# A change to a kernel

A Trainium2 kernel in raw Bass. Each change is traced through the code before it is run; then its result is given, and at the end why.

## The inputs

From the reference program:

~~~python
kernel_name = 'mk_seq_postln_d1_jaxref_r8_0e5d3e'
~~~

The reference program's inputs, by name, type and shape:

~~~text
L0_attn_x: float32 [4, 512, 128]
L0_attn_wq: float32 [128, 128]
L0_attn_wk: float32 [128, 128]
L0_attn_wv: float32 [128, 128]
L0_attn_wgq: float32 [128, 64]
L0_attn_wgk: float32 [128, 64]
L0_attn_wgv: float32 [128, 64]
L0_attn_r_out_w: float32 [64, 128]
L0_attn_gate_local_w: float32 [16, 8]
L0_attn_gate_remote_w: float32 [16, 8]
L0_attn_w_out: float32 [128, 128]
L0_ffn_W1: float32 [8, 128, 512]
L0_ffn_b1: float32 [8, 512]
L0_ffn_W2: float32 [8, 512, 128]
L0_ffn_b2: float32 [8, 128]
~~~

## The kernel

This version passes the check below. Parts that the changes do not touch are left out, as marked.

~~~python
from contextlib import ExitStack
import concourse.bass as bass
from concourse import mybir
ALU = mybir.AluOpType
ACT = mybir.ActivationFunctionType
AX = mybir.AxisListType
F32 = mybir.dt.float32
BF16 = mybir.dt.bfloat16
I32 = mybir.dt.int32
U32 = mybir.dt.uint32
P = 128
NEG = -1.0e30
ROUND = 12582912.0
def bass_windowed_latent_attention_hash_moe(
    nc, x, wq, wk, wv, wgq, wgk, wgv, r_out_w, gate_l, gate_r, w_out, W1, b1, W2, b2, out, seg,
):
    NB, S, D = x.shape
    H, HD = gate_l.shape
    LD = wgq.shape[1]
    LH = LD // HD
    W = 32
    NL = 64
    CH = S // NL
    LB = P // CH
    GO = 2 * P
    VG = W * 2 + 2 * 16
    E, _, F = W1.shape
    FC = F // P
    KT_ = S // P
    T = NB * KT_
    BLK = P // W
    HP = H // 2
    LP = LH // 2
    PW = 2 * HD + 2
    SCALE = float(HD) ** -0.5
    EPS = 1e-5
    SEG = seg.shape[0] // E
    XW = D + 1
    EARLY = T - KT_
    FULL = (EARLY * P - E * (P - 1) + P - 1) // P
    HEAD = FULL - 1
    WR = 3
    TS = 40
    GT = P // TS
    TT = -(-E // GT)
    LAST = (T * P + E * (P - TS - 1)) // P
    NT2 = LAST - FULL
    ENTRIES = NT2 + 1
    SLOTS = LAST + 1
    ORDER = [1, 2, 3, 0, 4, 5, 6, 7]
    with ExitStack() as ctx:
        def sb(name, shape, dt=F32):
            return ctx.enter_context(nc.sbuf_tensor(name, shape, dt))
        def bank(name, dt=F32):
            return ctx.enter_context(nc.psum_tensor(name, [P, 512], dt))
        def sem(name):
            return ctx.enter_context(nc.semaphore(name))
        x_tok = sb("x_tok", [P, T, D])
# ... lines 59 to 75 left out
        KT = sb("KT", [P, 2, S])
        QT = sb("QT", [P, 2, S])
# ... lines 78 to 80 left out
        GQT = sb("GQT", [P, 2, S])
# ... lines 82 to 107 left out
        before = sb("before", [P, P], BF16)
# ... lines 109 to 123 left out
        Z = E
# ... lines 125 to 140 left out
        table = sb("table", [1, ENTRIES, 4], I32)
        bound_table = sb("bound_table", [1, 2], I32)
        w1_s = sb("w1_s", [P, E + 1, F])
        w2_s = sb("w2_s", [P, E + 1, FC, D])
# ... lines 145 to 152 left out
        w1f = sb("w1f", [P, WR, 2, F])
        w1a, w1b, w2a, w2b = (sb(n, [P, F]) for n in ("w1a", "w1b", "w2a", "w2b"))
        xs = sb("xs", [P, D])
        xsT = sb("xsT", [P, P])
        ha = sb("ha", [P, FC, P])
        hb = sb("hb", [P, FC, P])
        hc = sb("hc", [P, FC, P])
        xb = sb("xb", [P, D])
# ... lines 161 to 167 left out
        xt = sb("xt", [P, TT, XW])
        xTt = sb("xTt", [P, E, TS])
        ysT = sb("ysT", [P, E, TS])
        y2t = sb("y2t", [P, TT, D])
        st2t = sb("st2t", [P, TT, 6])
        mv2t = sb("mv2t", [P, TT, 2])
        rstd2t = sb("rstd2t", [P, TT])
        yot = sb("yot", [P, TT, D])
        bS = [ctx.enter_context(nc.psum_tensor(f"bS{j}", [P, 1024], F32)) for j in range(2)]
        own = [bS[j][:].rearrange("p (z c) -> p z c", c=256)[:, 0:4:3, :] for j in range(2)]
        bT = bank("bT")
        bV = bank("bV")
        bJ = bank("bJ")
        bL = bank("bL")
        rT, rM, aT, wO = (bL[:, i * P:(i + 1) * P] for i in range(4))
        bA, bB, bX, bY = bS[0][:, 0:512], bS[0][:, 512:1024], bS[1][:, 0:512], bV
        slot_sum = [bS[1][:, 512:1024], bV, bT]
        slot_turn = [bJ, bT, bS[1][:, 512:1024]]
        slot_back = [bJ, bL, bJ]
        slot_hidden = [(ha, bA), (hb, bB), (hc, bX)]
        x_in = [sem(f"x_in{b}") for b in range(NB)]
        wk_in, wq_in, wgq_in, wg_in, wv_in, wo_in, g_in = (
            sem(n) for n in ("wk_in", "wq_in", "wgq_in", "wg_in", "wv_in", "wo_in", "g_in"))
        gmat_ok = sem("gmat_ok")
        ident_ok = sem("ident_ok")
        spare_ok = sem("spare_ok")
        heads_ok = sem("heads_ok")
        masks_ok = sem("masks_ok")
        vconst_ok = sem("vconst_ok")
        pj_ready = sem("pj_ready")
        pj_free = sem("pj_free")
# ... lines 199 to 232 left out
        full_ok = sem("full_ok")
# ... lines 234 to 238 left out
        first_in = sem("first_in")
        half_down = sem("half_down")
        w2a_ok = sem("w2a_ok")
        w2b_ok = sem("w2b_ok")
        xb_ok = sem("xb_ok")
        w1a_ok = sem("w1a_ok")
        w1b_ok = sem("w1b_ok")
        tail_in = [sem(f"tail_in{t}") for t in range(TT)]
        tail_up = sem("tail_up")
        tail_out = sem("tail_out")
# ... lines 249 to 263 left out
        table_ok = sem("table_ok")
# ... lines 265 to 274 left out
        up_b = sem("up_b")
        relu = sem("relu")
        relu_b = sem("relu_b")
        down = sem("down")
# ... lines 279 to 290 left out
        def behind_latent(t):
            b, k = divmod(t, KT_)
            return {0: [("xT", b + 1)], 1: [("Q", b + 1)]}.get(k, []) if b + 1 < NB else []
        def behind_remote(t):
            b, k = divmod(t, KT_)
            u = [("G", b + 1)] if k == 2 and b + 1 < NB else []
            if k == 1 and 2 <= b < NB:
                u.append(("R", b - 2))
            return u
        def behind_weighing(t):
            b, k = divmod(t, KT_)
            u = {0: [("K", b + 1)], 1: [("GQ", b + 1)]}.get(k, []) if b + 1 < NB else []
            if t == 2:
                u.append(("B", 0))
            return u
        def others(t):
            return behind_latent(t) + behind_remote(t) + behind_weighing(t)
# ... lines 308 to 310 left out
        for use in (first_uses + early_uses + [("V", 0)] + others(0)
                    + [u for t in range(1, T + 3) for u in [("R", NB - 2)] * (t == T - 1) + [("V", t)] * (t < T) + others(t)]):
            pj[use] = len(pj)
        early_bank = {("WT", 0): bS[0][:, 0:512], ("WG", 0): bS[0][:, 512:1024], ("K", 0): bT, ("Q", 0): bS[1][:, 0:512], ("GQ", 0): bV, ("G", 0): bL}
        block = ctx.enter_context(nc.Block())
        def load_table(eng, tab, entries, ready, most, least=0):
            eng.wait_ge(ready, 1)
            return [eng.value_load(tab[0:1, i:i + 1], min_val=least, max_val=most) for i in entries]
        rows1, experts1 = table1[:, 0, :], table1[:, 1, :]
        def load_bound(eng):
            return load_table(eng, bound_table, [0], table_ok, LAST, FULL + 1)[0]
        def entry_of(k):
            return nc.s_assert_within(k - FULL, 0, NT2 - 1,
                                      skip_runtime_bounds_check_because="the loop ends at the table's last entry")
        def first_expert(eng, name):
            kept_expert = eng.alloc_register(name)
            eng.reg_mov(kept_expert, load_table(eng, table[:, 0, :], [1], table_ok, E - 1)[0])
            return kept_expert
        def load_next(eng, k):
            at = entry_of(k)
            return eng.value_load(table[0:1, bass.ds(at, 1), 2:3].rearrange("a n c -> a (n c)"),
                                  min_val=0, max_val=E - 1)
        def groups_of(t):
            return range(t * GT, min((t + 1) * GT, E))
        def expand(eng, dst, src, mask, n):
            return eng.tensor_tensor(
                dst, src.unsqueeze(1).to_broadcast([src.shape[0], n, src.shape[1]]),
                mask.unsqueeze(2).to_broadcast([src.shape[0], n, src.shape[1]]), ALU.mult)
        @block.sync
        def _(sp):
            xr = x.rearrange("b (k p) d -> b p k d", p=P)
            def load_x(b):
                sp.dma_start(x_tok[:, b * KT_:(b + 1) * KT_, :], xr[b]).then_inc(x_in[b], 16)
# ... lines 344 to 356 left out
            for t in range(T):
# ... lines 358 to 363 left out
                if t >= T - E - 4:
                    e = t - (T - E - 4)
                    if e <= E:
                        sp.dma_start(w1_s[:, e, :], W1[e % E]).then_inc(f_in, 16)
                        sp.dma_start(w2_s[:, e, :, :], W2[e % E].rearrange("(c p) d -> p c d", p=P)).then_inc(f_in, 16)
            def load_full_weights(j):
                if j >= WR:
                    sp.wait_ge(up_b, j - WR + 1)
                for s in range(2):
                    sp.dma_start(w1f[:, j % WR, s, :].unsqueeze(1),
                                 W1[bass.ds((experts[j] + s) % E, 1)].rearrange("e p f -> p e f")).then_inc(w1f_in[j % WR], 16)
            rows, experts = [], []
            for j in range(FULL):
                rows += load_table(sp, rows1, [j], full_ok, E * SEG - P)
                if j == 0:
                    experts += load_table(sp, experts1, [j], full_ok, E - 1)
                    load_full_weights(j)
                    sp.wait_ge(scattered, 16 * EARLY)
                sp.dma_start(xrow[:, j * XW:(j + 1) * XW], seg[bass.ds(rows[j], P), :]).then_inc(full_in[j], 16)
                if 1 <= j + 1 < WR:
                    experts += load_table(sp, experts1, [j + 1], full_ok, E - 1)
                    load_full_weights(j + 1)
            for j in range(WR, FULL):
                experts += load_table(sp, experts1, [j], full_ok, E - 1)
                load_full_weights(j)
            sp.sem_inc(tile_in, 16 * FULL)
            sp.sem_inc(kept, 16 * FULL)
            def load_tile(k, row):
                sp.wait_ge(kept, k * 16)
                sp.wait_ge(xT_up, k)
                sp.dma_start(xs[:], seg[bass.ds(row, P), 0:D]).then_inc(tile_in, 16)
                sp.dma_start(xrow[:, bass.ds(k * XW, XW)], seg[bass.ds(row, P), :]).then_inc(kept, 16)
            tail = load_table(sp, tail_table, range(E), tails_ok, E * SEG - TS)
            last = load_bound(sp)
            e = load_table(sp, table[:, 0, :], [1], table_ok, E - 1)[0]
            for s, w1_to, w2_to in ((0, w1a, w2a), (1, w1b, w2b)):
                a = (e + s) % E
                sp.dma_start(w1_to[:].unsqueeze(1),
                             W1[bass.ds(a, 1)].rearrange("e p f -> p e f")).then_inc(first_in, 16)
                sp.dma_start(w2_to[:].rearrange("p (c d) -> p c d", c=FC),
                             W2[bass.ds(a, 1)].rearrange("e (c p) d -> p (e c) d", p=P)).then_inc(first_in, 16)
            sp.wait_ge(scattered_late, 16 * KT_)
            for g in range(E):
                h = (g % GT) * TS
                sp.dma_start(xt[h:h + TS, g // GT, :], seg[bass.ds(tail[g], TS), :]).then_inc(tail_in[g // GT], 16)
            with sp.Fori(FULL, last) as k:
                at = entry_of(k)
                load_tile(k, sp.value_load(table[0:1, bass.ds(at, 1), 0:1].rearrange("a n c -> a (n c)"),
                                           min_val=0, max_val=E * SEG - P))
            sp.wait_ge(xT_up, last)
            sp.dma_start(xs[:], seg[(E - 1) * SEG:(E - 1) * SEG + P, 0:D]).then_inc(tile_in, 16)
        @block.gpsimd
        def _(pool):
            count = [0]
            def link(ins):
                count[0] += 1
                ins.then_inc(pool_step, 1)
                pool.wait_ge(pool_step, count[0])
            def keep(v, base, pattern, mult, fill=0.0):
                link(nc.gpsimd.affine_select(out=v, in_=v, compare_op=ALU.is_ge, fill=fill, base=base,
                                             pattern=pattern, channel_multiplier=mult))
            link(nc.gpsimd.memset(ident[:], 0.0))
            nc.gpsimd.affine_select(out=ident[:], in_=ident[:], compare_op=ALU.not_equal, fill=1.0, base=0,
                                    pattern=[[-1, P]], channel_multiplier=1).then_inc(ident_ok, 1)
# ... lines 428 to 444 left out
            def latent_constants():
                link(nc.gpsimd.memset(headmask[:], 1.0 / CH))
                keep(headmask[:], 0, [[-LB, LH], [0, HD]], 1)
                keep(headmask[:], LB - 1, [[LB, LH], [0, HD]], -1)
            def negated_identity():
                link(nc.gpsimd.memset(minus[:], 0.0))
                nc.gpsimd.affine_select(out=minus[:], in_=minus[:], compare_op=ALU.not_equal, fill=-1.0, base=0,
                                        pattern=[[-1, P]], channel_multiplier=1).then_inc(minus_ok, 1)
            def latent_counts():
                link(nc.gpsimd.tensor_scalar(
                    GVx[:, :, :, :, 2 * HD:].rearrange("p q m a c -> p (q m) a c"),
                    headmask[:].rearrange("p (a c d) -> p a c d", c=2, d=HD)[:, :, :, 0].unsqueeze(1).to_broadcast(
                        [P, 2 * KT_, LP, 2]), float(CH), None, ALU.mult))
# ... lines 458 to 477 left out
            def slot_shares():
                link(nc.gpsimd.memset(share[:], 0.0))
                for i, first in enumerate((0, 1, 1 - E)):
                    ins = nc.gpsimd.affine_select(out=share[:], in_=share[:], compare_op=ALU.not_equal, fill=1.0,
                                                  base=first, pattern=[[1, E], [0, TS]], channel_multiplier=-1)
                    if i < 2:
                        link(ins)
                    else:
                        ins.then_inc(share_ok, 1)
            def gate_columns():
                pool.wait_ge(g_in, 32)
                for q in range(2):
                    nc.gpsimd.tensor_scalar(gmat[:, q * H:(q + 1) * H], blk16[:], gcol[:, q:q + 1], None,
                                            ALU.mult).then_inc(gmat_ok, 1)
            def expand_k(t):
                b, k = divmod(t, KT_)
                if k == 0:
                    pool.wait_ge(pj_free, pj[("K", b)] + 1)
                expand(nc.gpsimd, Kx[:, b % 2, :, W + k * P:W + (k + 1) * P], KT[:, b % 2, k * P:(k + 1) * P],
                       slot4[:], 4).then_inc(kx_done, 1)
# ... lines 498 to 513 left out
            def layernorm(t):
                q = t % 2
                pool.wait_ge(stats, t + 1)
                link(nc.gpsimd.tensor_scalar(rstd[:, q, :], mv[:, q, 1:2], EPS, None, ALU.add))
                ins = nc.gpsimd.tensor_tensor(rstd[:, q, :], rstd[:, q, :], half[:, 0:1], ALU.pow)
                if t == T - 1:
                    ins.then_inc(rstd_ok, 1)
                    return
                link(ins)
                nc.gpsimd.tensor_scalar(x1[:, t, 0:D], y[:, q, :], mv[:, q, 0:1], rstd[:, q, :],
                                        ALU.subtract, ALU.mult).then_inc(ln_done, 1)
            def scatter(c, rows, done):
                pool.wait_ge(placed, c + 1)
                if c == 0:
                    pool.wait_ge(padded, 16)
                for t in rows:
                    pool.wait_ge(ln_done, t + 1)
                    nc.gpsimd.indirect_dma_start(seg, bass.IndirectOffsetOnAxis(ap=pos[:, t:t + 1], axis=0),
                                                 x1[:, t, :], None).then_inc(done, 16)
            latent_constants()
            gate_columns()
# ... lines 535 to 564 left out
            def deviation(k):
                s = min(k, FULL - 1) if isinstance(k, int) else FULL - 1
                pool.wait_ge(bn2, k + 1)
                nc.gpsimd.tensor_tensor(rstd2[:, s:s + 1], mv2[:, s, 1:2], half[:, 1:2], ALU.add).then_inc(rs_eps, 1)
                pool.wait_ge(rs_eps, k + 1)
                nc.gpsimd.tensor_tensor(rstd2[:, s:s + 1], rstd2[:, s:s + 1], half[:, 0:1], ALU.pow).then_inc(rs_ok, 1)
            def store(k, at):
                pool.wait_ge(out_in, k * 16)
                nc.gpsimd.tensor_copy(idx[:], at.bitcast(U32)).then_inc(idx_ok, 1)
                pool.wait_ge(table_ok, 1)
                pool.wait_ge(idx_ok, k + 1)
                pool.wait_ge(yo_ok, k + 1)
                nc.gpsimd.indirect_dma_start(
                    rows_out, bass.IndirectOffsetOnAxis(ap=idx[:], axis=0), yo[:, FULL - 1, :], None,
                    bounds_check=T * P - 1, oob_is_err=False).then_inc(out_in, 16)
# ... lines 580 to 597 left out
            def tail_deviation(t):
                pool.wait_ge(tail_bn2, t + 1)
                n = len(groups_of(t)) * TS
                nc.gpsimd.tensor_tensor(rstd2t[0:n, t:t + 1], mv2t[0:n, t, 1:2], half[0:n, 1:2], ALU.add).then_inc(tail_eps, 1)
                pool.wait_ge(tail_eps, t + 1)
                nc.gpsimd.tensor_tensor(rstd2t[0:n, t:t + 1], rstd2t[0:n, t:t + 1], half[0:n, 0:1],
                                        ALU.pow).then_inc(tail_rs, 1)
            def tail_store(t):
                n = len(groups_of(t)) * TS
                pool.wait_ge(tail_in[t], 16 * len(groups_of(t)))
                pool.wait_ge(tail_yo, t + 1)
                nc.gpsimd.indirect_dma_start(
                    rows_out, bass.IndirectOffsetOnAxis(ap=xt[0:n, t, D:XW].bitcast(U32), axis=0), yot[0:n, t, :], None,
                    bounds_check=T * P - 1, oob_is_err=False).then_inc(tail_stored, 16)
# ... lines 612 to 617 left out
            tail_store(2)
            pool.wait_ge(table_ok, 1)
            pool.wait_ge(out_in, last * 16)
            pool.wait_ge(tail_stored, 16 * TT)
        @block.scalar
        def _(act):
# ... lines 624 to 669 left out
            def exp(t, j):
# ... lines 671 to 678 left out
                if j < 2:
                    nc.scalar.activation(Pr[:, t % 2, j, :].rearrange("p (z c) -> p z c", z=2), own[j], ACT.Exp,
                                         scale=SCALE).then_inc(exped[j], 1)
                else:
                    n = (k + 1) * P
                    nc.scalar.activation(Pr[:, t % 2, 2, 0:n], bS[0][:, 256:256 + n], ACT.Exp,
                                         scale=SCALE).then_inc(exped[2], 1)
            def turned_copy(t, j):
                u = 3 * t + j
                act.wait_ge(turned, u + 1)
                if t >= 1:
                    act.wait_ge(pv_done, u - 2)
                m = 4 if j < 2 else t % KT_ + 1
                nc.scalar.copy(PTs[:, j, 0:m, :],
                               bT[:, 0:m * P].rearrange("p (c q) -> p c q", c=m)).then_inc(turned_out, 1)
            act.wait_ge(ident_ok, 1)
            nc.scalar.activation(warm[:], ident[0:1, 0:1], ACT.Exp)
            act.wait_ge(vconst_ok, 1)
            for use in first_uses + early_uses:
                take(use)
            def relus(dst, src, k, sem_up, bias_of, n, begin=0):
                act.wait_ge(sem_up, k + 1)
                for c in range(begin, n):
                    nc.scalar.activation(dst[:, c, :], src[:, c * P:(c + 1) * P], ACT.Relu,
                                         bias=bias_of(c)).then_inc(relu, 1)
            def columns_copy(k):
                act.wait_ge(xT_up, k + 1)
                nc.scalar.copy(xsT[:], bX[:, 0:P]).then_inc(xT_out, 1)
            for t in range(T + 3):
                if t >= 3:
                    act.wait_ge(attT_up, t - 2)
                    nc.scalar.copy(attT[:], aT).then_inc(attT_out, 1)
                for j in range(2):
                    if 1 <= t <= T:
                        turned_copy(t - 1, j)
                if t == T - 1:
                    take(("R", NB - 2))
                if t < T:
                    take(("V", t))
                if 2 <= t < T + 2:
                    act.wait_ge(remT_up, t - 1)
                    nc.scalar.copy(remT[:], rT).then_inc(remT_out, 1)
                if t == T + 1:
                    for s in (w1a_ok, w1b_ok, w2a_ok, w2b_ok):
                        act.sem_inc(s, FULL + 1)
                    act.sem_inc(half_down, FULL)
                    experts = load_table(act, experts1, [0, 1], full_ok, E - 1)
                if 1 <= t <= T:
                    turned_copy(t - 1, 2)
                if t < T:
                    exp(t, 0)
                for use in behind_latent(t):
                    take(use)
                if t < T:
                    exp(t, 2)
                    exp(t, 1)
                for use in behind_remote(t) + behind_weighing(t):
                    take(use)
            columns_copy(0)
            act.wait_ge(b1c_ok, 1)
            def bias_of(e):
                return lambda c: b1c[:, bass.ds(e * FC + c, 1)]
            def bias_at(e):
                return lambda c: b1c[:, e * FC + c:e * FC + c + 1]
            relus(ha, bA, 0, up_a, bias_of(experts[0]), FC)
            for j in range(FULL):
                if j + 1 < FULL:
                    columns_copy(j + 1)
                    relus(hb, bB, j, up_b, bias_of(experts[j] + 1), FC)
                    if j + 2 < FULL:
                        experts += load_table(act, experts1, [j + 2], full_ok, E - 1)
                    relus(ha, bA, j + 1, up_a, bias_of(experts[j + 1]), FC)
                    act.wait_ge(down, j + 1)
                    nc.scalar.copy(fsum[:, j, :], bY[:, 0:D]).then_inc(f_out, 1)
            relus(hb, bB, HEAD, up_b, bias_of(experts[HEAD] + 1), FC // 2)
            columns_copy(FULL)
            relus(hb, bB, HEAD, up_b, bias_of(experts[HEAD] + 1), FC, FC // 2)
            for t in range(TT):
                n = len(groups_of(t))
                act.wait_ge(tail_up, t + 1)
                nc.scalar.copy(xTt[:, t * GT:t * GT + n, :],
                               slot_turn[t][:, 0:n * TS].rearrange("p (g r) -> p g r", g=n)).then_inc(tail_out, 1)
            act.wait_ge(down, FULL)
            nc.scalar.copy(fsum[:, HEAD, :], bY[:, 0:D]).then_inc(f_out, 1)
            w1v = w1_s[:].rearrange("p e f -> p (e f)")
            w2v = w2_s[:].rearrange("p e c d -> p (e c d)")
            last = load_bound(act)
            act.wait_ge(f_in, 32 * (E + 1))
            kept_expert = first_expert(act, "act_expert")
            with act.Fori(FULL, last) as k:
                e = act.snap(kept_expert, min_val=0, max_val=E - 1)
                act.wait_ge(up_a, k + 1)
                act.wait_ge(full_ok, 1)
                for c in range(FC):
                    nc.scalar.activation(ha[:, c, :], bA[:, c * P:(c + 1) * P], ACT.Relu,
                                         bias=bias_of(e)(c)).then_inc(relu, 1)
                after = load_next(act, k)
                act.reg_mov(kept_expert, after)
                act.wait_ge(full_ok, 1)
                nc.scalar.copy(w1a[:], w1v[:, bass.ds(after * F, F)]).then_inc(w1a_ok, 1)
                act.wait_ge(up_b, k + 1)
                act.wait_ge(full_ok, 1)
                nc.scalar.copy(w1b[:], w1v[:, bass.ds(after * F + F, F)]).then_inc(w1b_ok, 1)
                act.wait_ge(half_down, k + 1)
                act.wait_ge(full_ok, 1)
                nc.scalar.copy(w2a[:], w2v[:, bass.ds(after * F, F)]).then_inc(w2a_ok, 1)
                act.wait_ge(down, k + 1)
                act.wait_ge(full_ok, 1)
                nc.scalar.copy(w2b[:], w2v[:, bass.ds(after * F + F, F)]).then_inc(w2b_ok, 1)
            for i, e in enumerate(ORDER):
                h, src = slot_hidden[i % 3]
                act.wait_ge(slot_up, i + 1)
                if i >= 3:
                    act.wait_ge(slot_down, i - 2)
                for c in range(FC):
                    nc.scalar.activation(h[:, c, 0:2 * TS], src[:, c * 2 * TS:(c + 1) * 2 * TS], ACT.Relu,
                                         bias=bias_at(e)(c)).then_inc(slot_relu, 1)
        @block.vector
        def _(dve):
            count = [0]
            def link(ins):
                count[0] += 1
                ins.then_inc(dve_step, 1)
                dve.wait_ge(dve_step, count[0])
# ... lines 803 to 822 left out
            def latent_masks(q):
                nc.vector.tensor_copy(GQT[LD:, q, :].rearrange("p (n c) -> p n c", c=CH),
                                      ident[LD:, LD:].unsqueeze(2).to_broadcast([LD, NL, CH])).then_inc(latent_ok, 1)
                nc.vector.tensor_copy(
                    GKx[LD:, q, :, :, :],
                    neg64[LD:, :].rearrange("p (m l) -> p m l", l=LB).unsqueeze(2).to_broadcast(
                        [LD, KT_, LH, LB])).then_inc(latent_ok, 1)
# ... lines 830 to 835 left out
            def pooled(b):
                dve.wait_ge(pj_free, pj[("xT", b)] + 1)
                link(nc.vector.tensor_reduce(xp[:, b % 2, :], xT[:, b % 2, W:].rearrange("p (n c) -> p n c", c=CH),
                                             AX.X, ALU.add))
                if b >= 1:
                    dve.wait_ge(pj_ready, pj[("G", b - 1)] + 1)
                nc.vector.tensor_copy(xph[:], xp[:, b % 2, :].rearrange("p (m l) -> p m l", l=LB).unsqueeze(2)
                                      .to_broadcast([P, KT_, LH, LB])).then_inc(xp_done, 1)
            def gates(t):
                dve.wait_ge(pj_free, pj[("V", t)] + 1)
                g = gat[:, t % KT_, :]
                link(nc.vector.tensor_scalar(g, gex[:, t % 2, :], 1.0, None, ALU.add))
                nc.vector.reciprocal(g, g).then_inc(gates_ok, 1)
# ... lines 849 to 879 left out
            def gate(t):
                q, b, k = t % 2, t // KT_, t % KT_
                dve.wait_ge(rem_up, t + 1)
                if t >= 1:
                    dve.wait_ge(attT_up, t)
                link(nc.vector.tensor_tensor(
                    att0[:].rearrange("p (h d) -> p h d", d=HD), rM.rearrange("p (h d) -> p h d", d=HD),
                    gat[:, k, H:].unsqueeze(2).to_broadcast([P, H, HD]), ALU.mult))
                nc.vector.tensor_tensor(att[:], att0[:], loc[:, q, :], ALU.add).then_inc(gated, 1)
            def residual(t):
                q = t % 2
                dve.wait_ge(proj_up, t + 1)
                if t >= 2:
                    dve.wait_ge(ln_done, t - 1)
                ins = nc.vector.tensor_tensor(y[:, q, :], wO, x_tok[:, t, :], ALU.add)
                ins.then_inc(summed, 1)
                dve.wait_ge(summed, t + 1)
                link(nc.vector.bn_stats(st[:, q, :], y[:, q, :]))
                nc.vector.bn_aggr(mv[:, q, :], st[:, q, :]).then_inc(stats, 1)
            def mark_rounded(c):
                m = len(chunks[c])
                dve.wait_ge(ln_done, chunks[c].stop)
                v = x1[:, chunks[c].start:chunks[c].stop, :]
                link(nc.vector.tensor_tensor(tsum[:, 0:m], v[:, :, 0], v[:, :, 1], ALU.add))
                link(nc.vector.tensor_scalar(near[:, 0:m], tsum[:, 0:m], ROUND, -ROUND, ALU.add, ALU.add))
                link(nc.vector.tensor_tensor(off[:, 0:m], near[:, 0:m], tsum[:, 0:m], ALU.subtract))
            def mark_truncated(c):
                m = len(chunks[c])
                nc.vector.tensor_scalar(over[:, 0:m], off[:, 0:m], 0.0, None, ALU.is_gt)
                link(nc.vector.tensor_scalar(frac[:, 0:m], off[:, 0:m], 0.0, None, ALU.not_equal))
                link(nc.vector.tensor_tensor(near[:, 0:m], near[:, 0:m], over[:, 0:m], ALU.subtract))
                link(nc.vector.scalar_tensor_tensor(frac[:, 0:m], tsum[:, 0:m], 0.0, frac[:, 0:m], ALU.is_lt, ALU.mult))
                link(nc.vector.tensor_tensor(near[:, 0:m], near[:, 0:m], frac[:, 0:m], ALU.add))
            def mark_group(c):
                m = len(chunks[c])
                link(nc.vector.tensor_scalar(off[:, 0:m], near[:, 0:m], 1.0 / E, 3.0 - 0.5 + 0.5 / E, ALU.mult, ALU.add))
                link(nc.vector.tensor_scalar(off[:, 0:m], off[:, 0:m], ROUND, -ROUND, ALU.add, ALU.add))
                link(nc.vector.scalar_tensor_tensor(near[:, 0:m], off[:, 0:m], -float(E), near[:, 0:m],
                                                    ALU.mult, ALU.add))
                nc.vector.tensor_tensor(onehot[:, 0:m, :], near[:, 0:m].unsqueeze(2).to_broadcast([P, m, E]),
                                        efl[:, E:2 * E].unsqueeze(1).to_broadcast([P, m, E]),
                                        ALU.is_equal).then_inc(marked, 1)
            def mark(c):
                mark_rounded(c)
                mark_truncated(c)
                mark_group(c)
# ... lines 926 to 940 left out
            def running(rows):
                src, dst, d = rows[0], rows[1], 1
                while d <= E:
                    link(nc.vector.tensor_tensor(dst[:, Z:], src[:, Z:], src[:, Z - d:Z + E + 1 - d], ALU.add))
                    src, dst, d = dst, (rows[2] if dst is rows[1] else rows[1]), 2 * d
                return src
            def full_tiles():
                dve.wait_ge(jrow_ok, 1)
                n, m = full[:, 0, :], full[:, 1, :]
                link(nc.vector.scalar_tensor_tensor(m[:, Z + 1:], nextrow[0:1, :], 1.0 / P, tile_scale[:, 0, :],
                                                    ALU.mult, ALU.add))
                link(nc.vector.tensor_scalar(n[:, Z + 1:], m[:, Z + 1:], ROUND, -ROUND, ALU.add, ALU.add))
                upto = running([n, m, full[:, 2, :]])
                link(nc.vector.tensor_scalar(upto[:, Z:], upto[:, Z:], float(FULL), None, ALU.min))
                return upto
            def take_tiles(upto):
                link(nc.vector.tensor_tensor(taken[:], upto[:, Z + 1:], upto[:, Z:Z + E], ALU.subtract))
            def spread(v, n):
                return v.unsqueeze(1).to_broadcast([1, n, E])
            def along(i, n):
                return jrow[:, i, 0:n].unsqueeze(2).to_broadcast([1, n, E])
            def full_rows(upto):
                n = FULL
                ends = spread(upto[:, Z + 1:], n)
                row, expert = found1[:, 0, :], found1[:, 1, :]
                link(nc.vector.tensor_tensor(reached[:, 0:n, :], ends, along(0, n), ALU.is_le))
                nc.vector.tensor_reduce(expert, reached[:, 0:n, 0:E - 1], AX.X, ALU.add)
                link(nc.vector.tensor_tensor(cover[:, 0:n, :], reached[:, 0:n, :], ends, ALU.mult))
                link(nc.vector.tensor_reduce(gone[:], cover[:, 0:n, :], AX.X, ALU.max))
                link(nc.vector.scalar_tensor_tensor(row, gone[:], -float(P), jrow[:, 1, 0:n], ALU.mult, ALU.add))
                link(nc.vector.scalar_tensor_tensor(row, expert, float(SEG), row, ALU.mult, ALU.add))
                nc.vector.tensor_copy(table1[:], found1[:]).then_inc(full_ok, 1)
            def count_tiles():
                link(nc.vector.tensor_scalar(tiles[:, 3, 0:E], nextrow[0:1, :], -float(TS), None, ALU.add))
# ... lines 975 to 1044 left out
            take_tiles(upto)
            experts += load_table(dve, experts1, [4], full_ok, E - 1)
            count_tiles()
            dve.wait_ge(b2_ok, 2)
            b2f = b2s[:].rearrange("p e d -> p (e d)")
            def moments(k, s):
                dve.wait_ge(y_ok, k + 1)
                nc.vector.bn_stats(st2[:], y2[:, s, :]).then_inc(bn1, 1)
                dve.wait_ge(table_ok, 1)
                dve.wait_ge(bn1, k + 1)
                nc.vector.bn_aggr(mv2[:, s, :], st2[:]).then_inc(bn2, 1)
            def full_sum(j):
                dve.wait_ge(f_out, j + 1)
                nc.vector.tensor_tensor(ysum[:], fsum[:, j, :], b2f[:, bass.ds(experts[j] * D, D)],
                                        ALU.add).then_inc(biased, 1)
            def finish(s):
                nc.vector.tensor_scalar(yo[:, s, :], y2[:, s, :], mv2[:, s, 0:1], rstd2[:, s:s + 1],
                                        ALU.subtract, ALU.mult).then_inc(yo_ok, 1)
            def column_copy(k):
                dve.wait_ge(xT_up, k + 1)
                dve.wait_ge(up_b, k)
                nc.vector.tensor_copy(xsT[:], bX[:, 0:P]).then_inc(xT_out, 1)
            finished = 0
            for j in range(FULL):
                full_sum(j)
                dve.wait_ge(full_in[j], 16)
                dve.wait_ge(biased, j + 1)
                nc.vector.scalar_tensor_tensor(y2[:, j, :], ysum[:], 0.5, xrow[:, j * XW:j * XW + D], ALU.mult,
                                               ALU.add).then_inc(y_ok, 1)
                moments(j, j)
                for _ in range(j - 1 if j in (2, 3) else 0):
                    dve.wait_ge(rs_ok, finished + 1)
                    finish(finished)
                    finished += 1
            while finished < HEAD:
                dve.wait_ge(rs_ok, finished + 1)
                finish(finished)
                finished += 1
            dve.sem_inc(relu_b, FULL * FC)
            dve.sem_inc(xb_ok, FULL)
            last1 = load_table(dve, bound_table, [1], table_ok, LAST - 1, FULL)[0]
            kept_expert = first_expert(dve, "dve_expert")
            with dve.Fori(HEAD, last1) as last:
                k = last + 1
                e = dve.snap(kept_expert, min_val=0, max_val=E - 1)
                dve.wait_ge(up_b, k + 1)
                dve.wait_ge(down, k)
                for c in range(FC):
                    nc.vector.tensor_scalar(hb[:, c, :], bB[:, c * P:(c + 1) * P],
                                            b1c[:, bass.ds(e * FC + FC + c, 1)], 0.0, ALU.add, ALU.max).then_inc(relu_b, 1)
                column_copy(k + 1)
                dve.wait_ge(out_in, last * 16)
                dve.wait_ge(rs_ok, k)
                finish(FULL - 1)
                dve.wait_ge(kept, k * 16 + 16)
                dve.wait_ge(y_ok, k)
                nc.vector.scalar_tensor_tensor(xb[:], b2f[:, bass.ds(e * D, D)], 0.5, xrow[:, bass.ds(k * XW, D)],
                                               ALU.mult, ALU.add).then_inc(xb_ok, 1)
                dve.reg_mov(kept_expert, load_next(dve, k))
                dve.wait_ge(down, k + 1)
                dve.wait_ge(xb_ok, k + 1)
                nc.vector.scalar_tensor_tensor(y2[:, FULL - 1, :], bL[:, 0:D], 0.5, xb[:], ALU.mult,
                                               ALU.add).then_inc(y_ok, 1)
                moments(k, FULL - 1)
            dve.wait_ge(table_ok, 1)
            dve.wait_ge(out_in, last1 * 16)
            dve.wait_ge(rs_ok, last1 + 1)
            finish(FULL - 1)
            def tail_flatten(t):
                n = len(groups_of(t))
                dve.wait_ge(slot_down, max(ORDER.index((g + s) % E) for g in groups_of(t) for s in range(2)) + 1)
                nc.vector.tensor_copy(ysT[:, t * GT:t * GT + n, :],
                                      slot_sum[t][:, 0:n * TS].rearrange("p (g r) -> p g r", g=n)).then_inc(tail_flat, 1)
            def tail_moments(t):
                n = len(groups_of(t)) * TS
                dve.wait_ge(tail_in[t], 16 * len(groups_of(t)))
                dve.wait_ge(tail_back, t + 1)
                nc.vector.scalar_tensor_tensor(y2t[0:n, t, :], slot_back[t][0:n, 0:D], 0.5, xt[0:n, t, 0:D], ALU.mult,
                                               ALU.add).then_inc(tail_y, 1)
                dve.wait_ge(tail_y, t + 1)
                nc.vector.bn_stats(st2t[0:n, t, :], y2t[0:n, t, :]).then_inc(tail_bn1, 1)
                dve.wait_ge(tail_bn1, t + 1)
                nc.vector.bn_aggr(mv2t[0:n, t, :], st2t[0:n, t, :]).then_inc(tail_bn2, 1)
            def tail_finish(t):
                n = len(groups_of(t)) * TS
                dve.wait_ge(tail_rs, t + 1)
                nc.vector.tensor_scalar(yot[0:n, t, :], y2t[0:n, t, :], mv2t[0:n, t, 0:1], rstd2t[0:n, t:t + 1],
                                        ALU.subtract, ALU.mult).then_inc(tail_yo, 1)
# ... lines 1133 to 1142 left out
        def _(pe):
            mm = nc.tensor.matmul
            def half_heads(w, c):
                return w[:].rearrange("p (a c d) -> p a c d", c=2, d=HD)[:, :, c, :]
# ... lines 1147 to 1281 left out
            def turn(t, j):
                u = 3 * t + j
                pe.wait_ge(exped[j], t + 1)
                if u >= 1:
                    pe.wait_ge(turned_out, u)
                for c in range(4 if j < 2 else t % KT_ + 1):
                    last = nc.tensor.transpose(bT[:, c * P:(c + 1) * P], Pr[:, t % 2, j, c * P:(c + 1) * P], ident[:])
                last.then_inc(turned, 1)
# ... lines 1290 to 1312 left out
            def keep_busy(n):
                for _ in range(n):
                    mm(bJ[:, 0:256], spare[:, 0:P], spare[:, 0:256], start=True, stop=True)
            def rank_last():
                n = NB - 1
                pe.wait_ge(marked, n + 1)
                pe.wait_ge(placed, n)
                oh = onehot[:].rearrange("p k e -> p (k e)")
                mm(bJ[:, 0:KT_ * E], before[:], oh, start=True, stop=False, skip_group_check=True)
                for i in range(1, KT_ + 1):
                    last = mm(bJ[:, i * E:(KT_ + 1) * E], ones[:], oh[:, 0:(KT_ + 1 - i) * E], start=False,
                              stop=(i == KT_), skip_group_check=True)
                last.then_inc(ranked, 1)
            def columns(k):
                if isinstance(k, int) and k < FULL:
                    pe.wait_ge(full_in[k], 16)
                    if k >= 1:
                        pe.wait_ge(xT_out, k)
                    nc.tensor.transpose(bX[:, 0:P], xrow[:, k * XW:k * XW + D], ident[:]).then_inc(xT_up, 1)
                else:
                    pe.wait_ge(tile_in, k * 16 + 16)
                    pe.wait_ge(xT_out, k)
                    nc.tensor.transpose(bX[:, 0:P], xs[:], ident[:]).then_inc(xT_up, 1)
            def up(bank_of, k, w, done):
                pe.wait_ge(xT_out, k + 1)
                for c in range(FC):
                    last = mm(bank_of(c)[:, c * P:(c + 1) * P], w[:, c * P:(c + 1) * P], xsT[:], start=True, stop=True)
                last.then_inc(done, 1)
            w2f = w2_s[:].rearrange("p e c d -> p (e c d)")
            def up_full(j, s):
                if s == 0:
                    pe.wait_ge(w1f_in[j % WR], 32 * (j // WR + 1))
                up(lambda c: bB if s else bA, j, w1f[:, j % WR, s, :], up_b if s else up_a)
            def down_full(j, s):
                if s == 0 and j >= 1:
                    pe.wait_ge(f_out, j)
                h = hb if s else ha
                for c in range(FC):
                    pe.wait_ge(relu, (2 * j + s) * FC + c + 1)
                    last = mm(bY[:, 0:D], h[:, c, :], w2f[:, bass.ds((experts[j] + s) * F + c * P, P)],
                              start=(s == 0 and c == 0), stop=(s == 1 and c == FC - 1))
                if s:
                    last.then_inc(down, 1)
            pe.wait_ge(spare_ok, 1)
            for _ in range(7):
# ... lines 1358 to 1425 left out
            def more_experts(js):
                experts.extend(load_table(pe, experts1, js, full_ok, E - 1))
            pe.wait_ge(f_in, 32 * (E + 1))
            experts = load_table(pe, experts1, [0, 1], full_ok, E - 1)
            up_full(0, 0)
            up_full(0, 1)
            for j in range(FULL):
# ... lines 1433 to 1435 left out
                if j + 1 < FULL:
                    up_full(j + 1, 0)
                else:
                    columns(FULL)
                if j + 2 < FULL:
                    more_experts([j + 2])
                down_full(j, 1)
                if j == 0:
                    rank_last()
                if j + 1 < FULL:
                    up_full(j + 1, 1)
                if j == FULL - 2:
                    last = load_bound(pe)
            for t in range(TT):
                n = len(groups_of(t)) * TS
                pe.wait_ge(tail_in[t], 16 * len(groups_of(t)))
                nc.tensor.transpose(slot_turn[t][:, 0:n], xt[0:n, t, 0:D], ident[0:n, 0:n]).then_inc(tail_up, 1)
            pe.wait_ge(summed, T)
            pe.wait_ge(first_in, 64)
            with pe.Fori(FULL, last) as k:
                pe.wait_ge(w1a_ok, k + 1)
                up(lambda c: bA, k, w1a, up_a)
                pe.wait_ge(w1b_ok, k + 1)
                up(lambda c: bB, k, w1b, up_b)
                pe.wait_ge(y_ok, k)
                pe.wait_ge(w2a_ok, k + 1)
                by_act = k * FC + FULL * FC
                for c in range(FC):
                    pe.wait_ge(relu, by_act + c + 1)
                    i = mm(bL[:, 0:D], ha[:, c, :], w2a[:, c * P:(c + 1) * P], start=(c == 0), stop=False)
                i.then_inc(half_down, 1)
                columns(k + 1)
                pe.wait_ge(w2b_ok, k + 1)
                for c in range(FC):
                    pe.wait_ge(relu_b, k * FC + c + 1)
                    i = mm(bL[:, 0:D], hb[:, c, :], w2b[:, c * P:(c + 1) * P], start=False, stop=(c == FC - 1))
                i.then_inc(down, 1)
            HF = P // 2
            def slot_pass_up(i):
                e = ORDER[i]
                dst = slot_hidden[i % 3][1]
                if i >= 3:
                    pe.wait_ge(slot_relu, FC * (i - 2))
                if e == 0:
                    cols = xTt[:, 0:E:E - 1, :]
                else:
                    cols = xTt[:, e - 1:e + 1, :].rearrange("p g r -> p (g r)")
                for c in range(FC):
                    for h in range(2):
                        to = dst[h * HF:(h + 1) * HF, c * 2 * TS:(c + 1) * 2 * TS]
                        last_up = mm(to.rearrange("p (g r) -> p g r", g=2) if e == 0 else to,
                                     w1_s[:, e, c * P + h * HF:c * P + (h + 1) * HF], cols, start=True, stop=True)
                last_up.then_inc(slot_up, 1)
            def slot_pass_down(i):
                e = ORDER[i]
                hid = slot_hidden[i % 3][0]
                groups = (0, E - 1) if e == 0 else (e - 1, e)
                parts = [(groups[0], 0), (groups[1], 1)] if e % GT == 0 else [(groups[0], 0)]
                for c in range(FC):
                    pe.wait_ge(slot_relu, FC * i + c + 1)
                    for g, q in parts:
                        n = TS if len(parts) == 2 else 2 * TS
                        at = (g % GT) * TS
                        for h in range(2):
                            last_down = mm(slot_sum[g // GT][h * HF:(h + 1) * HF, at:at + n],
                                           w2_s[:, e, c, h * HF:(h + 1) * HF], hid[:, c, q * TS:q * TS + n],
                                           start=False, stop=False, skip_group_check=True)
                last_down.then_inc(slot_down, 1)
            def slot_biases(t):
                gs = groups_of(t)
                mm(slot_sum[t][:, 0:len(gs) * TS], b2q[:],
                   share[:, gs.start:gs.stop, :].rearrange("p g r -> p (g r)"), start=True, stop=False,
                   skip_group_check=True)
            def turn_back(t):
                n = len(groups_of(t)) * TS
                pe.wait_ge(tail_flat, t + 1)
                if t == 1:
                    pe.wait_ge(y_ok, last)
                if t == 2:
                    pe.wait_ge(tail_y, 1)
                nc.tensor.transpose(slot_back[t][0:n, 0:D],
                                    ysT[:, t * GT:t * GT + len(groups_of(t)), :].rearrange("p g r -> p (g r)"),
                                    ident[:]).then_inc(tail_back, 1)
            pe.wait_ge(b2q_in, 16)
            pe.wait_ge(share_ok, 1)
            pe.wait_ge(f_out, FULL)
            pe.wait_ge(tail_out, TT)
            for t in range(TT):
                slot_biases(t)
# ... lines 1525 to 1537 left out
_INS = ["L0_attn_x", "L0_attn_wq", "L0_attn_wk", "L0_attn_wv", "L0_attn_wgq", "L0_attn_wgk", "L0_attn_wgv",
        "L0_attn_r_out_w", "L0_attn_gate_local_w", "L0_attn_gate_remote_w", "L0_attn_w_out",
        "L0_ffn_W1", "L0_ffn_b1", "L0_ffn_W2", "L0_ffn_b2"]
def kernel(**inputs):
# ... lines 1542 to 1547 left out
    for name in _INS:
        a = _np.ascontiguousarray(inputs[name])
        arrays[f"in_{name}"] = a
        args.append(nc.dram_tensor(f"in_{name}", a.shape, _mybir.dt.from_np(a.dtype), kind="ExternalInput").ap())
    shape = inputs["L0_attn_x"].shape
    args.append(nc.dram_tensor("out0", shape, F32, kind="ExternalOutput").ap())
    n = shape[0] * shape[1]
    experts = inputs["L0_ffn_W1"].shape[0]
    args.append(nc.dram_tensor("groups", (experts * (n + P), P + 1), F32, kind="Internal").ap())
# ... lines 1557 to 1560 left out
~~~

## The check

Each version is built for the chip and then run in the instruction-level simulator with its race detector on. The run must end, and the outputs must be finite and agree with the reference within bounds. A version can fail by a data race, a semaphore race, a deadlock, NaN or inf, wrong values, a read of memory that it has not written, or a refusal by the build. The simulator fills memory that was never written with NaN and refuses most reads of bytes that still belong to an earlier tile.

## Change 1, to the kernel above

~~~diff
--- before.py
+++ after.py
@@ -40,6 +40,7 @@
     FULL = (EARLY * P - E * (P - 1) + P - 1) // P
     HEAD = FULL - 1
     WR = 3
+    BA = FC // 2
     TS = 40
     GT = P // TS
     TT = -(-E // GT)
@@ -180,7 +181,7 @@
         bJ = bank("bJ")
         bL = bank("bL")
         rT, rM, aT, wO = (bL[:, i * P:(i + 1) * P] for i in range(4))
-        bA, bB, bX, bY = bS[0][:, 0:512], bS[0][:, 512:1024], bS[1][:, 0:512], bV
+        bA, bB, bX, bY, bC = bS[0][:, 0:512], bS[0][:, 512:1024], bS[1][:, 0:512], bV, bT
         slot_sum = [bS[1][:, 512:1024], bV, bT]
         slot_turn = [bJ, bT, bS[1][:, 512:1024]]
         slot_back = [bJ, bL, bJ]
@@ -396,20 +397,32 @@
             tail = load_table(sp, tail_table, range(E), tails_ok, E * SEG - TS)
             last = load_bound(sp)
             e = load_table(sp, table[:, 0, :], [1], table_ok, E - 1)[0]
-            for s, w1_to, w2_to in ((0, w1a, w2a), (1, w1b, w2b)):
-                a = (e + s) % E
+            sp.sem_inc(w2a_ok, 16 * FULL)
+            sp.sem_inc(w2b_ok, 16 * FULL)
+            def load_w2(to, e, done):
+                sp.dma_start(to[:].rearrange("p (c d) -> p c d", c=FC),
+                             W2[bass.ds(e, 1)].rearrange("e (c p) d -> p (e c) d", p=P)).then_inc(done, 16)
+            for s, w1_to in ((0, w1a), (1, w1b)):
                 sp.dma_start(w1_to[:].unsqueeze(1),
-                             W1[bass.ds(a, 1)].rearrange("e p f -> p e f")).then_inc(first_in, 16)
-                sp.dma_start(w2_to[:].rearrange("p (c d) -> p c d", c=FC),
-                             W2[bass.ds(a, 1)].rearrange("e (c p) d -> p (e c) d", p=P)).then_inc(first_in, 16)
+                             W1[bass.ds((e + s) % E, 1)].rearrange("e p f -> p e f")).then_inc(first_in, 16)
+            load_w2(w2a, e, w2a_ok)
+            load_w2(w2b, (e + 1) % E, w2b_ok)
+            row = load_table(sp, table[:, 0, :], [0], table_ok, E * SEG - P)[0]
+            last1 = load_table(sp, bound_table, [1], table_ok, LAST - 1, FULL)[0]
             sp.wait_ge(scattered_late, 16 * KT_)
+            load_tile(FULL, row)
             for g in range(E):
                 h = (g % GT) * TS
                 sp.dma_start(xt[h:h + TS, g // GT, :], seg[bass.ds(tail[g], TS), :]).then_inc(tail_in[g // GT], 16)
-            with sp.Fori(FULL, last) as k:
-                at = entry_of(k)
-                load_tile(k, sp.value_load(table[0:1, bass.ds(at, 1), 0:1].rearrange("a n c -> a (n c)"),
-                                           min_val=0, max_val=E * SEG - P))
+            with sp.Fori(FULL, last1) as k:
+                at = entry_of(k) + 1
+                row, e = [sp.value_load(table[0:1, bass.ds(at, 1), i:i + 1].rearrange("a n c -> a (n c)"),
+                                        min_val=0, max_val=most) for i, most in ((0, E * SEG - P), (1, E - 1))]
+                sp.wait_ge(half_down, k + 1)
+                load_w2(w2a, e, w2a_ok)
+                load_tile(k + 1, row)
+                sp.wait_ge(down, k + 1)
+                load_w2(w2b, (e + 1) % E, w2b_ok)
             sp.wait_ge(xT_up, last)
             sp.dma_start(xs[:], seg[(E - 1) * SEG:(E - 1) * SEG + P, 0:D]).then_inc(tile_in, 16)
         @block.gpsimd
@@ -719,7 +732,7 @@
                     act.wait_ge(remT_up, t - 1)
                     nc.scalar.copy(remT[:], rT).then_inc(remT_out, 1)
                 if t == T + 1:
-                    for s in (w1a_ok, w1b_ok, w2a_ok, w2b_ok):
+                    for s in (w1a_ok, w1b_ok):
                         act.sem_inc(s, FULL + 1)
                     act.sem_inc(half_down, FULL)
                     experts = load_table(act, experts1, [0, 1], full_ok, E - 1)
@@ -778,13 +791,11 @@
                 nc.scalar.copy(w1a[:], w1v[:, bass.ds(after * F, F)]).then_inc(w1a_ok, 1)
                 act.wait_ge(up_b, k + 1)
                 act.wait_ge(full_ok, 1)
+                for c in range(BA):
+                    nc.scalar.activation(hb[:, c, :], bB[:, c * P:(c + 1) * P], ACT.Relu,
+                                         bias=bias_of(e + 1)(c)).then_inc(relu, 1)
+                act.wait_ge(full_ok, 1)
                 nc.scalar.copy(w1b[:], w1v[:, bass.ds(after * F + F, F)]).then_inc(w1b_ok, 1)
-                act.wait_ge(half_down, k + 1)
-                act.wait_ge(full_ok, 1)
-                nc.scalar.copy(w2a[:], w2v[:, bass.ds(after * F, F)]).then_inc(w2a_ok, 1)
-                act.wait_ge(down, k + 1)
-                act.wait_ge(full_ok, 1)
-                nc.scalar.copy(w2b[:], w2v[:, bass.ds(after * F + F, F)]).then_inc(w2b_ok, 1)
             for i, e in enumerate(ORDER):
                 h, src = slot_hidden[i % 3]
                 act.wait_ge(slot_up, i + 1)
@@ -1080,7 +1091,7 @@
                 dve.wait_ge(rs_ok, finished + 1)
                 finish(finished)
                 finished += 1
-            dve.sem_inc(relu_b, FULL * FC)
+            dve.sem_inc(relu_b, FULL * (FC - BA))
             dve.sem_inc(xb_ok, FULL)
             last1 = load_table(dve, bound_table, [1], table_ok, LAST - 1, FULL)[0]
             kept_expert = first_expert(dve, "dve_expert")
@@ -1089,8 +1100,8 @@
                 e = dve.snap(kept_expert, min_val=0, max_val=E - 1)
                 dve.wait_ge(up_b, k + 1)
                 dve.wait_ge(down, k)
-                for c in range(FC):
-                    nc.vector.tensor_scalar(hb[:, c, :], bB[:, c * P:(c + 1) * P],
+                for c in range(BA, FC):
+                    nc.vector.tensor_scalar(hb[:, c, :], bC[:, c * P:(c + 1) * P],
                                             b1c[:, bass.ds(e * FC + FC + c, 1)], 0.0, ALU.add, ALU.max).then_inc(relu_b, 1)
                 column_copy(k + 1)
                 dve.wait_ge(out_in, last * 16)
@@ -1451,23 +1462,27 @@
                 pe.wait_ge(tail_in[t], 16 * len(groups_of(t)))
                 nc.tensor.transpose(slot_turn[t][:, 0:n], xt[0:n, t, 0:D], ident[0:n, 0:n]).then_inc(tail_up, 1)
             pe.wait_ge(summed, T)
-            pe.wait_ge(first_in, 64)
+            pe.wait_ge(first_in, 32)
+            pe.wait_ge(tail_out, 2)
             with pe.Fori(FULL, last) as k:
                 pe.wait_ge(w1a_ok, k + 1)
                 up(lambda c: bA, k, w1a, up_a)
                 pe.wait_ge(w1b_ok, k + 1)
-                up(lambda c: bB, k, w1b, up_b)
+                up(lambda c: bB if c < BA else bC, k, w1b, up_b)
                 pe.wait_ge(y_ok, k)
-                pe.wait_ge(w2a_ok, k + 1)
-                by_act = k * FC + FULL * FC
+                pe.wait_ge(w2a_ok, k * 16 + 16)
+                by_act = k * (FC + BA) + FULL * (FC - BA)
                 for c in range(FC):
                     pe.wait_ge(relu, by_act + c + 1)
                     i = mm(bL[:, 0:D], ha[:, c, :], w2a[:, c * P:(c + 1) * P], start=(c == 0), stop=False)
                 i.then_inc(half_down, 1)
                 columns(k + 1)
-                pe.wait_ge(w2b_ok, k + 1)
+                pe.wait_ge(w2b_ok, k * 16 + 16)
                 for c in range(FC):
-                    pe.wait_ge(relu_b, k * FC + c + 1)
+                    if c < BA:
+                        pe.wait_ge(relu, by_act + FC + c + 1)
+                    else:
+                        pe.wait_ge(relu_b, k * (FC - BA) + c - BA + 1)
                     i = mm(bL[:, 0:D], hb[:, c, :], w2b[:, c * P:(c + 1) * P], start=False, stop=(c == FC - 1))
                 i.then_inc(down, 1)
             HF = P // 2
~~~

### Trace

1. The diff, in order.
 - Constant `BA = FC // 2`; the new name `bC` is the bank `bT`.
 - SP: pre-counts `w2a_ok` and `w2b_ok` by `16 * FULL`. Weights W2 for w2a/w2b come by DMA. Tile FULL is loaded before the tail rows. The loop runs to `last1`, fetching table entry k+1 columns 0 and 1, waiting on `half_down` and `down`.
 - ACT: drops its pre-counts of `w2a_ok`/`w2b_ok`. In the loop it drops the w2 copies with their `half_down` and `down` waits, and adds BA Relu chunks bB to hb.
 - DVE: does chunks BA..FC from `bC`; its pre-count shrinks.
 - PE: waits `first_in` 32 and `tail_out` 2, splits up_b over bB and bC, and uses new `relu`, `relu_b`, `w2a_ok` and `w2b_ok` thresholds.

2. Sizes. One bank is 512 fp32 and bA holds FC chunks of 128, so FC is at most 4. The tails lie in three tiles of GT = 128 // 40 = 3, and ORDER names 8 experts, so E = 8. With FC = 4, BA = 2: hb chunks 0,1 come from bB columns 0:256, and chunks 2,3 from bT columns 256:512. PE writes exactly those before `up_b`, so no unwritten column is read.

3. Does the `relu` count agree? The FULL phase gives 2·FC per tile, 2·FC·FULL in all. At k = FULL, `by_act` = FULL·(FC+BA) + FULL·(FC−BA) = 2·FC·FULL. Each ACT trip then adds FC for ha and BA for hb, in that order, and `by_act` grows by FC+BA. PE waits by_act+1..FC, then by_act+FC+1..FC+BA. For `relu_b`, the pre-count is 2·FULL, and the first PE wait at c = 2 is 2·FULL+1, then 2·FULL+2; the next trip wants 2·FULL+3. Both series match on the first, a middle and the last trip.

4. Can PE overwrite bB or bC while it is read? `up` into bB in trip k+1 follows PE's trip-k waits `relu, by_act + FC + c + 1`, which cover both ACT reads of bB. bC is covered by the `relu_b` waits. ACT on bB and DVE on bC touch different banks, so the collision the Trainium skill's PSUM page describes for two engines in one bank × quadrant does not arise between them.

5. The old tenant of bT is `slot_turn[1]`, transposed by PE and copied by ACT. Tail copies increment `tail_out` in the order t = 0,1,2, so `pe.wait_ge(tail_out, 2)` means the bT copy is finished. Copy t = 2 reads `bS[1][:, 512:1024]`, which the loop leaves alone. Could this wait hang? ACT reaches those copies after the HEAD relus, `columns_copy(FULL)` and `tail_up`, all of which PE issues before this wait. The later tenant `slot_sum[2]` comes after all `relu_b` waits. No cycle and no overlap here.

6. ACT lost its `half_down` and `down` waits. Does anything still hold its writes to ha and hb? Trip k+1 writes ha after `up_a` ≥ k+2. PE issues that up after trip k's down matmuls, and the Trainium skill's TensorE page says MATMULs start and complete in program order. The FULL phase already orders ha by `up_a` alone. hb chunks 0,1 are written after `up_b` ≥ k+1, which follows trip k−1's reads the same way. w1a and w1b are copied after `up_a`/`up_b`, as before. The first slot pass writes ha after `slot_up`, also behind the loop's matmuls. The removed waits are covered.

7. `bias_of(e + 1)` is used after `act.reg_mov(kept_expert, after)`, whereas earlier uses of `e` came before the move. Does `e` change? It is made by `act.snap(kept_expert, ...)`, the call that turns a register into a value so that rewriting the register does not affect it. So `e` stays the current expert, unlike a value built straight from the register. b1c reaches (e+1)·FC + c, and DVE's `e * FC + FC + c` already addresses that range; `b1c_ok` was awaited by ACT.

8. SP, first trips. `w2a_ok` is 16·FULL, then +16 once W2 lands; PE in trip FULL waits 16·FULL+16. `w2b_ok` is alike. Trip k = FULL waits `half_down` ≥ FULL+1: ACT contributes FULL and PE one. ACT's increment precedes the relus that PE awaits before its own, so only the pair reaches the value. The half_down matmul is the last reader of w2a, so the w2a DMA is safe. `down` ≥ k+1 guards w2b likewise. PE cannot increment either again before SP has waited, since the next trip needs that same SP load; only one load per semaphore is in flight.

9. Tiles. `load_tile(FULL)` needs `kept` 16·FULL, given by SP itself, and `xT_up` ≥ FULL, from `columns(FULL-1)`. PE's `columns(FULL)` then waits `tile_in` 16·FULL+16. In trip k, SP loads tile k+1 after half_down k+1, and PE reaches `columns(k + 1)` just after that increment. xs is overwritten after `xT_up` ≥ k+1, hence after `columns(k)` read it.
 Last: SP's final k is last−2, loading tile last−1 and its w2 weights. PE's final trip, last−1, runs `columns(last)`, fed by the closing xs DMA, which waits `xT_up` ≥ last, from `columns(last-1)` in trip last−2. Nothing is missing or waits in a ring.

10. Does `last1` equal last−1? DVE runs Fori(HEAD, last1) with k = last+1, i.e. k = FULL..last1, while PE runs FULL..last−1, so they agree. Could SP's loop be empty, last1 = FULL? That would leave only one remaining tile. Tails take at most TS = 40 rows of each of 8 experts, so T·P − 320 rows need full tiles. With T = 16 and KT_ = 4, for example, FULL = 647 // 128 = 5 and at least 14 tiles are needed. An empty loop does not occur there.

11. Bounds: k ≤ LAST−2, so `at` ≤ NT2−1 by the bound, and the assert range plus one reaches NT2 = ENTRIES−1, inside `table`. The xrow slot k+1 is at most LAST−1. Column 1 of entry 0 serves as its expert in `first_expert`; the filling of later entries falls in partly omitted lines and is not guessed at. `(e + 1) % E` matches the wrap of w2_s.

12. DMA from W2 in DRAM and the ACT and DVE reads of PSUM are legal; hb is written in SBUF. `first_in` now carries two DMAs, and its wait is the full 32. No fault emerges. The riskiest access is DVE's and PE's use of `bT` as `bC`, closed by `pe.wait_ge(tail_out, 2)` and the `relu_b` waits; next is the late use of `e`, closed by `snap`. The forecast is a pass.

Verdict before the run: it passes the check (chance of passing: 84 in 100).

### Result

The version passed the check. It also gave the right result on a Trainium2 chip.

## Why change 1 passed

A near version failed with a data race:

~~~text
PsumBankConflict: PSUM bank conflict (core 0): PE WRITE(bT) and the earlier Activation READ(bT) both use PSUM bank 4, partitions 0-31, and nothing orders them: the earlier instruction is Activation instruction #261 and engine PE is only synchronized with Activation instructions through #259.
Prior Instruction I-1903 : ACT TensorCopy wait:S[tail_up]>=2 out=[dt.float32@xTt_set+120:[[320, 128], [1, 120]]] in=[dt.float32@bT_set:[[512, 128], [1, 120]]]  update:S[tail_out]++1
[cut]
~~~

From that version to this one:

~~~diff
--- before.py
+++ after.py
@@ -1464,4 +1464,5 @@
             pe.wait_ge(summed, T)
             pe.wait_ge(first_in, 32)
+            pe.wait_ge(tail_out, 2)
             with pe.Fori(FULL, last) as k:
                 pe.wait_ge(w1a_ok, k + 1)
~~~

The easiest place to break was the new tenant of PSUM bank `bT`. The change makes `bC` a second name for `bT`, so `up(lambda c: bB if c < BA else bC, k, w1b, up_b)` writes the bank inside PE's loop. Just before, `bT` is `slot_turn[1]`: PE transposes tail tile 1 into it and ACT copies it out. The line that keeps this right is `pe.wait_ge(tail_out, 2)`: ACT's copies go in the order t = 0, 1, 2, so a count of 2 means the copy from `bT` is complete.

The near version differs by that line alone. Its message names the pair: a PE write to `bT` and the earlier ACT read I-1903, which waits `tail_up` >= 2 and increments `tail_out`, so it is the t = 1 copy. It is ACT instruction #261, while PE was ordered only through #259; the waits giving #259 are likely the `relu` waits of the last full tile.

Before the change the loop wrote no `bT`, and its next use there came after `pe.wait_ge(tail_out, TT)`. The rule is in the message and the Trainium skill's PSUM page: two engines must not touch one bank and quadrant unordered.

The trace in hindsight. The forecast was right, and step 5 decided it, with the line the near version lacks. Recounting `by_act` (2·FC·FULL at k = FULL), the `relu_b` thresholds, `tile_in` and the table bound gives the same numbers. Step 2 took FC = 4, and step 10 T = 16 and KT_ = 4, as examples; step 10's tail limit rests on the partly left-out `count_tiles`. Step 6's claim about `ha` in the FULL phase leans on left-out PE lines. The pass settles, for the tested inputs, step 11's doubt about the expert column of later table entries and step 7's late use of `e` after `reg_mov`.

To carry over. When a change gives a loop a PSUM bank that an earlier phase used, find the last reader of that bank on another engine and check that the writer is synchronized with that reader before its first write in the loop (here by `pe.wait_ge(tail_out, 2)`), not only after the loop.
